# A change to a kernel

A Trainium2 kernel in Tile for eight cores. Each change is traced through the code before it is run; then its result is given, and at the end why.

## The inputs

From the reference program:

~~~python
kernel_name = 'mk_xattn_ffn_d1_seqx_r8_bc0f2d'
~~~

The reference program's inputs, by name, type and shape, before any split over the cores:

~~~text
x: bfloat16 [16, 128, 256]
ctx_2048: bfloat16 [16, 128, 256]
L0_xattn_time_decay: bfloat16 [256]
L0_xattn_time_first: bfloat16 [256]
L0_ffn_gate_w: bfloat16 [704, 256]
L0_ffn_up_w: bfloat16 [704, 256]
L0_ffn_down_w: bfloat16 [256, 704]
L0_ffn_gate_s: bfloat16 [704]
L0_ffn_up_s: bfloat16 [704]
L0_ffn_down_s: bfloat16 [256]
~~~

## The kernel

This version passes the check below.

~~~python
import concourse.bass as bass
import concourse.tile as tile
from concourse import mybir
from concourse.libnrt import (
    PhysicalAddress,
    get_dma_mask_from_physical,
    logical_to_physical_core_id,
)
BF = mybir.dt.bfloat16
F32 = mybir.dt.float32
ACTF = mybir.ActivationFunctionType
ALU = mybir.AluOpType
ET = mybir.EngineType
EPS = 1e-5
EH = float.fromhex("0x1.50p-17")
NS = 88
CN = [120, 120, 116, 116, 116, 116]
GROUPS = [(0, slice(1, 4)), (0, slice(4, 8)), (1, slice(1, 3)), (1, slice(4, 7)), (1, slice(3, 8, 4))]
CO = [0, 120, 240, 356, 472, 588]
def input_shard_spec():
    s = ("core_a", "core_b", "hbm")
    return {
        "x": (s, None, None),
        "ctx_2048": (s, None, None),
        "L0_ffn_gate_w": (s, None),
        "L0_ffn_up_w": (s, None),
        "L0_ffn_down_w": (s, None),
        "L0_ffn_gate_s": (s,),
        "L0_ffn_up_s": (s,),
        "L0_ffn_down_s": (s,),
    }
def kernel(tc, ins, outs):
    nc = tc.nc
    x, ctx = ins["x"], ins["ctx_2048"]
    td, tf = ins["L0_xattn_time_decay"], ins["L0_xattn_time_first"]
    gw, uw, dw = ins["L0_ffn_gate_w"], ins["L0_ffn_up_w"], ins["L0_ffn_down_w"]
    gs, us, ds = ins["L0_ffn_gate_s"], ins["L0_ffn_up_s"], ins["L0_ffn_down_s"]
    out = outs[0]
    ve, sc, gp, pe, sy = nc.vector, nc.scalar, nc.gpsimd, nc.tensor, nc.sync
    B2 = range(2)
    with (
        tc.sbuf_pool(name="sb", bufs=1) as sb,
        tc.psum_pool(name="ps", bufs=1) as ps,
        tc.manual_schedule(engines={ET.PE, ET.DVE, ET.Activation, ET.SP, ET.Pool}),
    ):
        def T(shape, dt, name):
            return sb.tile(shape, dt, name=name)
        xt = [T([128, 256], BF, f"xt{b}") for b in B2]
        ct = T([128, 2, 256], BF, "ct")
        gun = T([NS, 2, 256], BF, "gun")
        dn = T([32, 708], BF, "dn")
        tdc, tdr = T([128, 2], BF, "tdc"), T([1, 256], BF, "tdr")
        tfr, wrow = T([1, 256], BF, "tfr"), T([128, 256], F32, "wrow")
        selw = T([128, 128], F32, "selw")
        epsr, one = T([128, 128], BF, "epsr"), T([128, 128], BF, "one")
        gst, ust, dst_ = T([NS, 1], BF, "gst"), T([NS, 1], BF, "ust"), T([32, 1], BF, "dst")
        mineG, mineD = T([128, 4, NS], BF, "mineG"), T([120, 6 * 32], BF, "mineD")
        allG, allD = T([128, 4, 8, NS], BF, "allG"), T([120, 8, 6 * 32], BF, "allD")
        every = [T([128, 8, 256], BF, f"every{b}") for b in B2]
        mine = [T([128, 256], BF, f"mine{b}") for b in B2]
        I, negI = T([128, 128], BF, "I")[:], T([128, 128], BF, "negI")[:]
        sc.preload_act_table_set("natural_log_exp_and_others")
        sy.dma_start(out=xt[0][:], in_=x[0])
        sy.dma_start(out=xt[1][:], in_=x[1])
        gp.dma_start(out=tdr[:], in_=td[:].rearrange("(a c) -> a c", a=1))
        gp.dma_start(out=tfr[:], in_=tf[:].rearrange("(a c) -> a c", a=1))
        sy.dma_start(out=tdc[:], in_=td[:].rearrange("(a p) -> p a", p=128))
        sy.dma_start(out=ct[:], in_=ctx[:, :, :].rearrange("b p c -> p b c"))
        sy.dma_start(out=gun[:, 0, :], in_=gw[:, :])
        sy.dma_start(out=gun[:, 1, :], in_=uw[:, :])
        sy.dma_start(out=dn[:, 0:704], in_=dw[:, :])
        Z = T([128, 512], BF, "Z")
        ve.memset(Z[:], 0.0)
        ve.memset(I, 0.0)
        ve.memset(negI, 0.0)
        Cd, Co, Cm = (T([128, 128], BF, n) for n in ("Cd", "Co", "Cm"))
        ve.memset(wrow[:], 0.0)
        ve.memset(selw[:], 1.0)
        ve.memset(one[:], 1.0)
        ve.memset(epsr[:], 0.0)
        ve.memset(epsr[0:1, :], EH)
        ve.memset(epsr[32:33, :], 1e-5 - EH)
        ve.memset(Cd[:], -1.0 / 256)
        ve.memset(Co[:], -1.0 / 256)
        ve.memset(Cm[:], 1.0 / 256)
        gp.affine_select(out=I, in_=I, compare_op=ALU.not_equal, fill=1.0, base=0,
                         pattern=[[-1, 128]], channel_multiplier=1)
        gp.affine_select(out=negI, in_=negI, compare_op=ALU.not_equal, fill=-1.0, base=0,
                         pattern=[[-1, 128]], channel_multiplier=1)
        gp.dma_start(out=gst[:], in_=gs[:].rearrange("(p a) -> p a", a=1))
        gp.dma_start(out=ust[:], in_=us[:].rearrange("(p a) -> p a", a=1))
        gp.dma_start(out=dst_[:], in_=ds[:].rearrange("(p a) -> p a", a=1))
        epst, nhalf = T([128, 1], F32, "epst"), T([128, 1], F32, "nhalf")
        ve.memset(nhalf[:], -0.5)
        ve.memset(epst[:], EPS)
        At = [T([128, 2, 129], BF, f"At{b}") for b in B2]
        Bt = [T([128, 2, 129], BF, f"Bt{b}") for b in B2]
        Gv = [T([128, 2, 129], BF, f"Gv{b}") for b in B2]
        FG = [T([128, 2, 2, 129], F32, f"FG{b}") for b in B2]
        Pt = [T([128, 2, 129], BF, f"Pt{b}") for b in B2]
        Et = [T([128, 2, 128], BF, f"Et{b}") for b in B2]
        for b in B2:
            ve.memset(FG[b][:, :, :, 0:1], 0.0)
            ve.memset(Gv[b][:, :, 0:1], 0.0)
            ve.memset(Pt[b][:, :, 0:1], 0.0)
            ve.memset(Et[b][:, :, 0:1], 1.0)
        ve.memset(dn[:, 704:708], 0.0)
        I32 = T([128, 128], F32, "I32")
        ve.tensor_copy(out=I32[:], in_=I)
        wdec, negw = T([128, 2], F32, "wdec"), T([128, 2], F32, "negw")
        with tc.collective(replica_groups=[list(range(8))],
                           shared_outs=[allG[:], allD[:], every[0][:], every[1][:]],
                           sems=2 + len(GROUPS)) as cc:
            stt = {}
            def stats(src, nm):
                st, mv = T([128, 6], F32, f"st{nm}"), T([128, 2], F32, f"mv{nm}")
                ve.bn_stats(out=st[:], in_=src)
                stt[nm] = mv
                def aggr():
                    ve.bn_aggr(out=mv[:], in_=st[:])
                return aggr
            def rstd_act(nm):
                rs, mv = T([128, 1], F32, f"rs{nm}"), stt[nm]
                sc.activation(rs[:], mv[:, 1:2], ACTF.Ln, bias=epst[:, 0:1])
                sc.activation(rs[:], rs[:], ACTF.Exp, scale=-0.5)
                stt[nm + "r"] = rs
            def norm(src, dst, nm):
                ve.tensor_scalar(out=dst, in0=src, scalar1=stt[nm][:, 0:1], scalar2=stt[nm + "r"][:, 0:1],
                                 op0=ALU.subtract, op1=ALU.mult)
            def mm(o, l, r, start=False):
                pe.matmul(o, lhsT=l, rhs=r, start=start, stop=True, skip_group_check=True)
            kt = [T([128, 256], BF, f"kt{b}") for b in B2]
            vT = T([128, 2, 2, 128], BF, "vT")
            def bank(name, tag, shape=(128, 2, 2, 128), dt=F32):
                return ps.tile(list(shape), dt, name=name, tag=tag, bufs=1)
            names = []
            def busy(n, name="p6", w=256):
                t = bank(f"busy{len(names)}", name, (128, 512))
                names.append(t)
                for _ in range(n):
                    mm(t[:, 0:w], Z[:, 0:128], Z[:, 0:w], start=True)
            busy(5, "p3", 512)
            busy(2, "p3")
            XF = [[bank(f"X{b}{c}", t, (128, 2, 128)) for c, t in enumerate(ts)]
                  for b, ts in enumerate((("p0", "p1"), ("p3", "p6")))]
            XE = [bank("XE0", "p2"), bank("XE1", "p4")]
            def kTw(b, c, start):
                mm(XF[b][c][:, 1, :], kt[b][:, c * 128:(c + 1) * 128], negI, start=start)
            def kTu(b):
                for c in B2:
                    s = slice(c * 128, (c + 1) * 128)
                    mm(XE[b][:, 0, c, :], kt[b][:, s], negI, start=(c == 0))
                for c in B2:
                    mm(XE[b][:, 0, c, :], wrow[:, c * 128:(c + 1) * 128], selw[:])
            def vTr(b):
                vps = bank(f"vps{b}", ("p5", "p7")[b], (128, 2, 128), BF)
                for c in B2:
                    pe.transpose(vps[:, c, :], ct[:, b, c * 128:(c + 1) * 128], I)
                return vps
            def scanP(b, c):
                ve.tensor_tensor_scan(Pt[b][:, c, 1:129], XF[b][c][:, 1, :],
                                      negw[:, c:c + 1].to_broadcast([128, 128]), 1e38, ALU.min, ALU.subtract)
            def diffs(b, c):
                mm(XF[b][c][:, 0, :], I, Pt[b][:, c, 0:128])
                mm(XF[b][c][:, :, :], negI, Pt[b][:, c:c + 1, 1:129].to_broadcast([128, 2, 128]))
            def diffE(b):
                mm(XE[b][:, 0], negI, Pt[b][:, :, 0:128])
            Ev = [T([128, 2, 128], BF, f"Ev{b}") for b in B2]
            N = [T([128, 2, 128], BF, f"N{b}") for b in B2]
            R = [T([128, 2, 128], BF, f"R{b}") for b in B2]
            yT = [T([128, 2, 128], BF, f"yT{b}") for b in B2]
            def expFG(b, c):
                sc.activation(FG[b][:, :, c, 1:129], XF[b][c][:, :, :], ACTF.Exp, scale=-1.0,
                              bias=negw[:, c:c + 1])
            def expE(b):
                sc.activation(Et[b][:, :, 1:128], XE[b][:, 0, :, 1:128], ACTF.Exp, scale=-1.0)
            def gv(b, c):
                gp.tensor_mul(out=Gv[b][:, c, 1:129], in0=FG[b][:, 1, c, 1:129], in1=vT[:, b, c, :])
            def ev(b):
                gp.tensor_mul(out=Ev[b][:], in0=Et[b][:], in1=vT[:, b])
            def flat(ap):
                return ap.rearrange("p c t -> p (c t)")
            def scan(dst, d1, b):
                ve.tensor_tensor_scan(flat(dst[b][:]), flat(FG[b][:, 0]), flat(d1), 0.0, ALU.mult, ALU.add)
            def scanc(dst, d1, b, c):
                ve.tensor_tensor_scan(dst[b][:, c], FG[b][:, 0, c], d1[:, c], 0.0, ALU.mult, ALU.add)
            def den(b):
                mm(XE[b][:, 1], I, Et[b][:])
                mm(XE[b][:, 1], I, Bt[b][:, :, 0:128])
            def recip(b, step):
                if step == 0:
                    sc.activation(XE[b][:, 0], XE[b][:, 1], ACTF.Ln)
                else:
                    sc.activation(R[b][:], XE[b][:, 0], ACTF.Exp, scale=-1.0)
            def num(b):
                ve.tensor_tensor(out=N[b][:], in0=At[b][:, :, 0:128], in1=Ev[b][:], op=ALU.add)
            def yy(b):
                ve.tensor_tensor(out=yT[b][:], in0=N[b][:], in1=R[b][:], op=ALU.mult)
            hT = T([128, 2, 2, 128], BF, "hT")
            hd = T([128, 6, 2, 128], BF, "hd")
            xc = [T([128, 256], BF, f"xc{b}") for b in B2]
            sq = [T([128, 2, 128], BF, f"sq{b}") for b in B2]
            rT = [T([128, 1, 128], F32, f"rT{b}") for b in B2]
            ln, acc = [], [None, None]
            def centre_x(b):
                gp.tensor_tensor(out=xc[b][:], in0=xt[b][:], in1=stt[f"a{b}"][:, 0:1].to_broadcast([128, 256]),
                                 op=ALU.subtract)
            def ln_x(b):
                ln.append(bank(f"ln{b}", ("p0", "p1")[b], (128, 4, 128)))
                for c in B2:
                    mm(ln[b][:, c, :], xc[b][:, c * 128:(c + 1) * 128], I, start=(c == 0))
                if b == 0:
                    mm(ln[b][:, 2, :], epsr[:], one[:])
            def ln_y(b):
                for c in B2:
                    for d in B2:
                        mm(ln[b][:, d, :], (Cd if c == d else Co)[:], yT[b][:, c, :])
            def square(b):
                sc.activation(sq[b][:], ln[b][:, 0:2], ACTF.Square)
            def var(b):
                for c in B2:
                    mm(ln[b][:, 2, :], Cm[:], sq[b][:, c, :])
            def rstdT(b):
                sc.activation(ln[b][:, 3], ln[b][:, 2], ACTF.Ln)
                sc.activation(rT[b][:, 0], ln[b][:, 3], ACTF.Exp, scale=-0.5)
            rc1, rs1 = T([128, 2, 128], F32, "rc1"), T([128, 1], F32, "rs1")
            lnr = []
            def copy_rc():
                ve.tensor_copy(out=rc1[:], in_=ln[1][:, 0:2])
            def var_col():
                lnr.append(bank("lnr", "p4", (128, 2, 128)))
                for c in B2:
                    mm(lnr[0][:, 0, 0:1], sq[1][:, c, :], Cm[:, 0:1], start=(c == 0))
                ve.tensor_scalar(out=rs1[:], in0=lnr[0][:, 0, 0:1], scalar1=EPS, scalar2=None, op0=ALU.add)
                gp.tensor_tensor(out=rs1[:], in0=rs1[:], in1=nhalf[:], op=ALU.pow)
            def spread_r():
                mm(lnr[0][:, 1, :], rs1[:].to_broadcast([128, 128]), I32[:])
            def normT1():
                ve.tensor_tensor(out=hT[:, 1], in0=rc1[:], in1=lnr[0][:, 1:2, :].to_broadcast([128, 2, 128]),
                                 op=ALU.mult)
            def normT(b):
                ve.tensor_tensor(out=hT[:, b], in0=ln[b][:, 0:2], in1=rT[b][:].to_broadcast([128, 2, 128]),
                                 op=ALU.mult)
            def resid(b):
                acc[b] = bank(f"acc{b}", ("p5", "p7")[b], (128, 256))
                mm(acc[b][:], I, xt[b][:], start=True)
                for c in B2:
                    mm(acc[b][:, c * 128:(c + 1) * 128], yT[b][:, c, :], I)
            gflat = allG[:].rearrange("p g r k -> p g (r k)")
            gut = {}
            free = ["p2", "p3", "p6", "p0", "p1", "p2", "p3"]
            def gate_up(b, p, js=B2):
                n = CN[2 * p]
                gu = bank(f"gu{b}{p}{js[0]}", free.pop(0), (128, 2, len(js), 128))
                first = True
                for i, jj in enumerate(js):
                    o = CO[2 * p + jj]
                    gut[b, 2 * p + jj] = gu, i
                    for q in B2:
                        for c in B2:
                            mm(gu[0:n, q, i, :], gflat[:, 2 * q + c, o:o + n], hT[:, b, c, :], start=first)
                            first = False
            def silu(b, p, js=B2):
                n, w, j = CN[2 * p], len(js), 2 * p + js[0]
                gu, _ = gut[b, j]
                sg = sb.tile([128, w, 128], BF, name=f"sg{w}", bufs=3)
                sc.activation(sg[0:n], gu[0:n, 0], ACTF.Silu)
                ve.tensor_tensor(out=hd[0:n, j:j + w, b, :], in0=gu[0:n, 1], in1=sg[0:n], op=ALU.mult)
            def down(b, p):
                for jj in B2:
                    j = 2 * p + jj
                    n = CN[j]
                    mm(acc[b][:], hd[0:n, j, b, :], allD[0:n, :, j * 32:j * 32 + 32])
            dg = T([NS, 2, NS], BF, "dg")
            dd = T([32, 32], BF, "dd")
            a0 = stats(xt[0][:], "a0")
            a0()
            rstd_act("a0")
            a1 = stats(xt[1][:], "a1")
            sc.activation(wdec[:], tdc[:], ACTF.Exp)
            a1()
            sc.activation(wrow[0:1, :], tdr[:], ACTF.Exp)
            rstd_act("a1")
            ve.tensor_scalar(out=tfr[:], in0=tfr[:], scalar1=52.0, scalar2=None, op0=ALU.min)
            ve.tensor_scalar(out=negw[:], in0=wdec[:], scalar1=256.0, scalar2=-1.0, op0=ALU.min, op1=ALU.mult)
            norm(xt[0][:], kt[0][:], "a0")
            ve.scalar_tensor_tensor(out=wrow[0:1, :], in0=wrow[0:1, :], scalar=256.0, in1=tfr[:],
                                    op0=ALU.min, op1=ALU.subtract)
            norm(xt[1][:], kt[1][:], "a1")
            gp.affine_select(out=Cd[:], in_=Cd[:], compare_op=ALU.not_equal, fill=255.0 / 256, base=0,
                             pattern=[[-1, 128]], channel_multiplier=1)
            centre_x(0)
            for q, s in enumerate((gst, ust)):
                gp.tensor_mul(out=dg[:, q, :], in0=I[0:NS, 0:NS], in1=s[:].to_broadcast([NS, NS]))
            centre_x(1)
            vps0 = vTr(0)
            kTw(0, 0, True)
            kTw(0, 1, True)
            vps1 = vTr(1)
            kTw(1, 0, True)
            kTw(1, 1, True)
            sc.copy(out=vT[:, 0], in_=vps0[:])
            sc.copy(out=vT[:, 1], in_=vps1[:])
            scanP(0, 0)
            scanP(0, 1)
            diffs(0, 0)
            expFG(0, 0)
            gv(0, 0)
            scanP(1, 0)
            diffs(0, 1)
            expFG(0, 1)
            gv(0, 1)
            scanP(1, 1)
            diffs(1, 0)
            expFG(1, 0)
            kTu(0)
            diffE(0)
            expE(0)
            gv(1, 0)
            ev(0)
            diffs(1, 1)
            expFG(1, 1)
            gps = bank("gps", "p5", (128, 4, NS))
            for q in B2:
                for c in B2:
                    mm(gps[:, 2 * q + c, :], gun[:, q, c * 128:(c + 1) * 128], dg[:, q, :], start=(q + c == 0))
            sc.copy(out=mineG[:], in_=gps[:])
            gi = cc.remote_dma_broadcast_einops(allG[:], mineG[:], remote_sem=cc.sems[0], repeat="R p g k -> S p g R k")
            scanc(Bt, FG[0][:, 1], 0, 0)
            scanc(Bt, FG[0][:, 1], 0, 1)
            den(0)
            kTu(1)
            diffE(1)
            recip(0, 0)
            gv(1, 1)
            expE(1)
            recip(0, 1)
            scanc(Bt, FG[1][:, 1], 1, 0)
            ev(1)
            gp.tensor_mul(out=dd[:], in0=I[0:32, 0:32], in1=dst_[:].to_broadcast([32, 32]))
            ln_x(0)
            ln_x(1)
            scan(At, Gv[0][:], 0)
            scanc(Bt, FG[1][:, 1], 1, 1)
            den(1)
            recip(1, 0)
            num(0)
            yy(0)
            recip(1, 1)
            ln_y(0)
            scan(At, Gv[1][:], 1)
            square(0)
            num(1)
            yy(1)
            busy(1)
            dps = bank("dps", "p7", (128, 6, 32))
            for j in range(6):
                mm(dps[0:120, j, :], dn[:, CO[j]:CO[j] + 120], dd[:], start=(j == 0))
            sc.copy(out=mineD[:], in_=dps[0:120].rearrange("p j d -> p (j d)"))
            di = cc.remote_dma_broadcast_einops(allD[:], mineD[:], remote_sem=cc.sems[1], repeat="R p f -> S p R f")
            busy(2)
            var(0)
            resid(0)
            rstdT(0)
            ln_y(1)
            square(1)
            sc.preload_act_table_set("silu_and_others")
            busy(4)
            normT(0)
            var_col()
            copy_rc()
            cc.wait_inc(cc.sems[0], gi, acquire=[allG[:]])
            cc.wait_inc(cc.sems[1], di, acquire=[allD[:]])
            gate_up(0, 0)
            gate_up(0, 1)
            spread_r()
            gate_up(0, 2)
            resid(1)
            silu(0, 0)
            normT1()
            silu(0, 1)
            silu(0, 2)
            down(0, 0)
            gate_up(1, 0)
            down(0, 1)
            down(0, 2)
            silu(1, 0)
            gate_up(1, 1)
            sc.copy(out=mine[0][:], in_=acc[0][:])
            silu(1, 1)
            gate_up(1, 2, (0,))
            gate_up(1, 2, (1,))
            silu(1, 2, (0,))
            silu(1, 2, (1,))
            down(1, 0)
            down(1, 1)
            down(1, 2)
            sc.copy(out=mine[1][:], in_=acc[1][:])
            ov = out[:, :, :].rearrange("(r b) p c -> b p r c", b=2)
            for arm in tc.SwitchCoreId([ET.Pool, ET.SP], n=256):
                r = arm.logical % 8
                tgt = logical_to_physical_core_id(arm.logical - r, arm.node_id_4, trn_type="TRN2")
                pa = PhysicalAddress.from_phys(tgt, node_id=arm.node_id_4)
                if r == 0:
                    sy.dma_start(out=ov[0][:, 0:1, :], in_=mine[0][:].rearrange("p (a c) -> p a c", a=1))
                    for i, (b, g) in enumerate(GROUPS):
                        if i == 2:
                            sy.dma_start(out=ov[1][:, 0:1, :], in_=mine[1][:].rearrange("p (a c) -> p a c", a=1))
                        cc.wait_inc(cc.sems[2 + i], 8 * len(range(8)[g]), acquire=[every[b][:, g]])
                        sy.dma_start(out=ov[b][:, g, :], in_=every[b][:, g, :])
                    continue
                avail = get_dma_mask_from_physical(arm.pa.phys, tgt)
                engs = [e for e in range(16) if avail >> e & 1]
                mask = sum(1 << e for e in engs[:8])
                for b in B2:
                    sem = cc.sems[2 + [a == b and r in range(8)[g] for a, g in GROUPS].index(True)]
                    cc.remote_dma(every[b][:, r, :], mine[b][:], remote_sem=sem,
                                  pid=pa.pnc, routing_id=pa.rid, dma_engine_mask=mask)
~~~

## The check

Each version is built for the chip and then run in the instruction-level simulator with its race detector on. The run must end, and the outputs must be finite and agree with the reference within bounds. A version can fail by a data race, a semaphore race, a deadlock, NaN or inf, wrong values, a read of memory that it has not written, or a refusal by the build. The simulator fills memory that was never written with NaN and refuses most reads of bytes that still belong to an earlier tile. Tile gives a tile its slot at its first write; tiles of one tag take their slots in the order in which the code first writes them, while other ready work may be reordered; a deadlock over slots is found when the kernel is built.

## Change 1, to the kernel above

~~~diff
--- before.py
+++ after.py
@@ -107,6 +107,8 @@
         ve.memset(dn[:, 704:708], 0.0)
         I32 = T([128, 128], F32, "I32")
         ve.tensor_copy(out=I32[:], in_=I)
+        dcut = T([128, 1], BF, "dcut")
+        ve.memset(dcut[:], 5.5)
         wdec, negw = T([128, 2], F32, "wdec"), T([128, 2], F32, "negw")
         with tc.collective(replica_groups=[list(range(8))],
                            shared_outs=[allG[:], allD[:], every[0][:], every[1][:]],
@@ -140,7 +142,7 @@
                 for _ in range(n):
                     mm(t[:, 0:w], Z[:, 0:128], Z[:, 0:w], start=True)
             busy(5, "p3", 512)
-            busy(2, "p3")
+            busy(3, "p3")
             XF = [[bank(f"X{b}{c}", t, (128, 2, 128)) for c, t in enumerate(ts)]
                   for b, ts in enumerate((("p0", "p1"), ("p3", "p6")))]
             XE = [bank("XE0", "p2"), bank("XE1", "p4")]
@@ -148,8 +150,8 @@
                 mm(XF[b][c][:, 1, :], kt[b][:, c * 128:(c + 1) * 128], negI, start=start)
             def kTu(b):
                 for c in B2:
-                    s = slice(c * 128, (c + 1) * 128)
-                    mm(XE[b][:, 0, c, :], kt[b][:, s], negI, start=(c == 0))
+                    mm(XE[b][:, 0, c, :], kt[b][:, c * 128:(c + 1) * 128], negI, start=(c == 0))
+            def wE(b):
                 for c in B2:
                     mm(XE[b][:, 0, c, :], wrow[:, c * 128:(c + 1) * 128], selw[:])
             def vTr(b):
@@ -203,8 +205,12 @@
             rT = [T([128, 1, 128], F32, f"rT{b}") for b in B2]
             ln, acc = [], [None, None]
             def centre_x(b):
-                gp.tensor_tensor(out=xc[b][:], in0=xt[b][:], in1=stt[f"a{b}"][:, 0:1].to_broadcast([128, 256]),
-                                 op=ALU.subtract)
+                if b == 0:
+                    ve.tensor_scalar(out=xc[b][:], in0=xt[b][:], scalar1=stt[f"a{b}"][:, 0:1], scalar2=None,
+                                     op0=ALU.subtract)
+                else:
+                    gp.tensor_tensor(out=xc[b][:], in0=xt[b][:], in1=stt[f"a{b}"][:, 0:1].to_broadcast([128, 256]),
+                                     op=ALU.subtract)
             def ln_x(b):
                 ln.append(bank(f"ln{b}", ("p0", "p1")[b], (128, 4, 128)))
                 for c in B2:
@@ -277,25 +283,26 @@
             a0()
             rstd_act("a0")
             a1 = stats(xt[1][:], "a1")
+            gp.tensor_tensor(out=tdc[:], in0=tdc[:], in1=dcut[:].to_broadcast([128, 2]), op=ALU.min)
             sc.activation(wdec[:], tdc[:], ACTF.Exp)
+            ve.tensor_scalar(out=tdr[:], in0=tdr[:], scalar1=5.5, scalar2=None, op0=ALU.min)
             a1()
+            rstd_act("a1")
             sc.activation(wrow[0:1, :], tdr[:], ACTF.Exp)
-            rstd_act("a1")
+            norm(xt[0][:], kt[0][:], "a0")
+            centre_x(0)
+            ve.tensor_scalar(out=negw[:], in0=wdec[:], scalar1=-1.0, scalar2=None, op0=ALU.mult)
             ve.tensor_scalar(out=tfr[:], in0=tfr[:], scalar1=52.0, scalar2=None, op0=ALU.min)
-            ve.tensor_scalar(out=negw[:], in0=wdec[:], scalar1=256.0, scalar2=-1.0, op0=ALU.min, op1=ALU.mult)
-            norm(xt[0][:], kt[0][:], "a0")
-            ve.scalar_tensor_tensor(out=wrow[0:1, :], in0=wrow[0:1, :], scalar=256.0, in1=tfr[:],
-                                    op0=ALU.min, op1=ALU.subtract)
             norm(xt[1][:], kt[1][:], "a1")
             gp.affine_select(out=Cd[:], in_=Cd[:], compare_op=ALU.not_equal, fill=255.0 / 256, base=0,
                              pattern=[[-1, 128]], channel_multiplier=1)
-            centre_x(0)
             for q, s in enumerate((gst, ust)):
                 gp.tensor_mul(out=dg[:, q, :], in0=I[0:NS, 0:NS], in1=s[:].to_broadcast([NS, NS]))
-            centre_x(1)
+            gp.tensor_tensor(out=wrow[0:1, :], in0=wrow[0:1, :], in1=tfr[:], op=ALU.subtract)
             vps0 = vTr(0)
             kTw(0, 0, True)
             kTw(0, 1, True)
+            kTu(0)
             vps1 = vTr(1)
             kTw(1, 0, True)
             kTw(1, 1, True)
@@ -304,6 +311,7 @@
             scanP(0, 0)
             scanP(0, 1)
             diffs(0, 0)
+            kTu(1)
             expFG(0, 0)
             gv(0, 0)
             scanP(1, 0)
@@ -313,7 +321,7 @@
             scanP(1, 1)
             diffs(1, 0)
             expFG(1, 0)
-            kTu(0)
+            wE(0)
             diffE(0)
             expE(0)
             gv(1, 0)
@@ -329,7 +337,7 @@
             scanc(Bt, FG[0][:, 1], 0, 0)
             scanc(Bt, FG[0][:, 1], 0, 1)
             den(0)
-            kTu(1)
+            wE(1)
             diffE(1)
             recip(0, 0)
             gv(1, 1)
@@ -337,9 +345,9 @@
             recip(0, 1)
             scanc(Bt, FG[1][:, 1], 1, 0)
             ev(1)
+            centre_x(1)
             gp.tensor_mul(out=dd[:], in0=I[0:32, 0:32], in1=dst_[:].to_broadcast([32, 32]))
             ln_x(0)
-            ln_x(1)
             scan(At, Gv[0][:], 0)
             scanc(Bt, FG[1][:, 1], 1, 1)
             den(1)
@@ -362,6 +370,7 @@
             var(0)
             resid(0)
             rstdT(0)
+            ln_x(1)
             ln_y(1)
             square(1)
             sc.preload_act_table_set("silu_and_others")
~~~

### Trace

1. Hunks in diff order.
- New `dcut` [128,1] BF, memset to 5.5 on DVE.
- The second `busy` goes from 2 to 3 matmuls, tag p3.
- `kTu` loses its `wrow`/`selw` half, which becomes `wE`. Both write `XE[b][:, 0]`, p2 for b=0 and p4 for b=1.
- `centre_x(0)` moves from Pool to DVE; b=1 stays on Pool.
- `tdc` and `tdr` are clamped at 5.5 before Exp, replacing the 256 clamp after it. `negw` becomes a multiply by -1. The `wrow` subtraction moves to Pool, and `rstd_act("a1")` goes ahead of the `wrow` Exp.
- `kTu(0)` now follows `kTw(0, 1, True)`, and `kTu(1)` follows `diffs(0, 0)`. `wE(0)` and `wE(1)` take the old places.
- `centre_x(1)` goes after `ev(1)`, and `ln_x(1)` after `rstdT(0)`.

2. `dcut`: is it written before its read? `ve.memset(dcut[:], 5.5)` precedes the collective block. The reader is `gp.tensor_tensor(out=tdc[:], ..., in1=dcut[:].to_broadcast([128, 2]), op=ALU.min)`. Operands are SBUF only, [128,2] with [128,1] widened to 2, so Pool never meets PSUM. 5.5 is exact in bf16. Tile orders DVE before Pool, and the `tdc` DMA before Pool. The in-place result then feeds `sc.activation(wdec[:], tdc[:], ACTF.Exp)`, a tracked dependency. The added SBUF is a few bytes per partition.

3. Clamp values: does the meaning change? Old: min(exp(td), 256). New: exp(min(td, 5.5)), with exp(5.5) = 244.7. The two agree for td ≤ 5.5. Above that, w is 244.7 instead of something between there and 256, and a decay of exp(-244.7) is zero in fp32 just as exp(-256) is. The row and column forms use the same bound on the same bf16 data: `tdr` by DVE `scalar1=5.5`, `tdc` by `dcut`. So `negw` and `wrow` agree, and w cancels in E, where P at t-1 carries +w and `wrow` subtracts it. For td ≤ 5.5 nothing differs at all.

4. `wrow` path. `ve.memset(wrow[:], 0.0)` fills all 128 rows; ACT writes row 0 with Exp of the clamped `tdr`; Pool computes row 0 minus `tfr`. `tfr` was clamped by DVE at 52 earlier in the code than the Pool line. The matmul with `selw` of ones sums the rows, so only row 0 contributes: w - u, the same quantity as the old `scalar_tensor_tensor`, which gave min(w,256) - u. Both readers `wE(0)` and `wE(1)` come after the Pool write in code, so the dependency is a read after write.

5. Does the new engine order make a wait cycle? Pool: `tdc` min needs DVE's `dcut` and a DMA. ACT: `wdec` needs Pool; `rstd_act("a1")` needs DVE's `a1()`; the `wrow` Exp needs DVE's `tdr` min. DVE: `tdr` min needs only a DMA, `a1()` needs its own `bn_stats`, `norm(xt[0])` needs ACT's a0 rstd, `negw` needs ACT's `wdec`, `norm(xt[1])` needs a1 rstd. Pool's `wrow` subtraction needs ACT's Exp and DVE's `tfr` min. Every arrow points to something earlier in code, so there is no cycle.

6. Does splitting `kTu` break the accumulation? XE is (128,2,2,128) fp32 = 2048 B, one whole bank. `kTu(0)`: c=0 has `start=True`, clearing the written bits of the bank and overwriting columns 0-127; c=1 without start finds clear bits, overwrites 128-255 and sets them. Between that and `wE(0)` the PE writes `vps1` (p7) and X banks p0, p1, p3 and p6, plus XE1 in p4. None has a start in p2. The Trainium skill's PSUM page limits a start's clearing to its own bank and quadrants, so the partial sums stay. `wE(0)` then adds at both c, and `diffE(0)` adds -P. For b=1, from `kTu(1)` to `wE(1)`, writes go to p0, p1, p2, p3, p5 and p6 only. `den(b)` uses half 1 of the bank without start, after the clear: first matmul overwrites, second adds, unchanged.

7. Slots by tag. p2: XE0 is the first tile, then gu00, then gu12(0). p4: XE1, then `lnr`. No tile of these tags precedes XE0 or XE1, so the earlier first write waits on nothing. p3: busy(5), busy(3), X10, in that order; the third matmul writes the same 256 columns of the same tile with `start=True` from the zeroed `Z`. `kt[1]`, needed by `kTu(1)`, was already needed by `kTw(1, 0, True)`.

8. `centre_x(0)` on DVE: `tensor_scalar` with bf16 in0, fp32 [128,1] scalar from `mv`, `scalar2=None`, the form already used with `op0` alone. `stt["a0"]` is filled by `a0()` well before. `xc[0]` is read by `ln_x(0)` later.

9. Moved `ln_x(1)`. Is `ln[1]` used before it is appended? `ln_x(0)` appends index 0. Intervening uses are `ln_y(0)`, `square(0)`, `var(0)` and `rstdT(0)`, all b=0. Then `ln_x(1)` appends index 1 and `ln_y(1)` follows at once. p1's previous tile X01 has its last reader in `expFG(0, 1)`, long before; the next p1 tile is gu11, first written at `gate_up(1, 1)`, after `copy_rc()` has read `ln[1][:, 0:2]`. `ln_x(1)` starts at c=0 and covers both halves, so `ln_y(1)` adds to set bits. Column block 2 of ln1 is never read, since b=1 takes `var_col`.

10. `centre_x(1)` writes `xc[1]` on Pool after `ev(1)`; its only reader is `ln_x(1)`, later still. `xt[1]` and `stt["a1"]` are never overwritten, so the delay sees the same bytes. The matmuls wait on Pool through Tile.

11. Collectives: `gi`, `di`, the waits, and the final `SwitchCoreId` arms are untouched, and no send buffer changes its writer. `dg` still has its `gst`/`ust` muls before `gps`.

12. Weighing: the riskiest new access is the bank p2/p4 accumulation left open between `kTu` and `wE`, closed by `start=(c == 0)` being the sole start in either bank until `wE`. Next is the clamp moved before Exp, closed by the vanishing decay above 5.5. No fault was found; the forecast is that the version passes.

Verdict before the run: it passes the check (chance of passing: 90 in 100).

### Result

The version was refused by the build.

~~~text
AssertionError: tensor_tensor on nc.gpsimd: min with in0 dt.bfloat16, in1 dt.bfloat16 and out dt.bfloat16 has no Pool-engine datapath: with a floating-point out the Pool engine runs only pow, or add, subtract and mult on floating-point inputs (neuron-cc: NCC_IBIR766 "the Pool engine only supports pow/add/subtract/mult for float TensorTensor", or NCC_IXCG966 / NCC_IXCG083 when in0 is a 32- or 64-bit integer); use nc.vector.tensor_tensor
~~~

## Trying a fix

The message names a `tensor_tensor` on `nc.gpsimd` with `min` and bf16 for in0, in1 and out. The only such line is the one change 1 adds: `gp.tensor_tensor(out=tdc[:], in0=tdc[:], in1=dcut[:].to_broadcast([128, 2]), op=ALU.min)`. With a floating-point output, Pool's `tensor_tensor` runs only pow, add, subtract and mult, so the build refuses the instruction before any ordering matters. The printed Pool calls that remain use multiply, subtract or pow, including the new `wrow` subtraction. The repair keeps the clamp at 5.5 before Exp but issues it on DVE. DVE already clamps `tdr` that way with an immediate, so the same form serves `tdc`, and `dcut`, which existed only as the Pool operand, has no reader left and goes.

~~~diff
--- before.py
+++ after.py
@@ -108,6 +108,4 @@
         I32 = T([128, 128], F32, "I32")
         ve.tensor_copy(out=I32[:], in_=I)
-        dcut = T([128, 1], BF, "dcut")
-        ve.memset(dcut[:], 5.5)
         wdec, negw = T([128, 2], F32, "wdec"), T([128, 2], F32, "negw")
         with tc.collective(replica_groups=[list(range(8))],
@@ -284,5 +282,5 @@
             rstd_act("a0")
             a1 = stats(xt[1][:], "a1")
-            gp.tensor_tensor(out=tdc[:], in0=tdc[:], in1=dcut[:].to_broadcast([128, 2]), op=ALU.min)
+            ve.tensor_scalar(out=tdc[:], in0=tdc[:], scalar1=5.5, scalar2=None, op0=ALU.min)
             sc.activation(wdec[:], tdc[:], ACTF.Exp)
             ve.tensor_scalar(out=tdr[:], in0=tdr[:], scalar1=5.5, scalar2=None, op0=ALU.min)
~~~

The refused Pool instruction is gone, and its replacement has the form of the accepted DVE clamp on `tfr`. On DVE it waits only for the `tdc` load, and ACT's `wdec` Exp follows it, so no wait cycle appears. What the refusal may have hidden is the Pool subtraction of bf16 `tfr` from fp32 `wrow`, or the accumulation left open between `kTu` and `wE`. Mixed dtypes already pass in `centre_x`, and no other start touches those banks. Chance of passing: 90 in 100.

The patched version passed the check.

The pass confirms that DVE accepts the `min` on `tdc` and that no second fault hid behind the refusal; the patched version was not run on a chip. The patch cures the fault for the check and keeps the clamp at 5.5 before Exp. It gives up only the placing of that clamp on Pool. In the cause, "The printed Pool calls that remain use multiply, subtract or pow" is too wide: `gp.affine_select` uses `ALU.not_equal`. It holds for Pool's arithmetic calls. "No other start touches those banks" holds only while the sums between `kTu` and `wE` are open: `gate_up` later starts in p2 and `var_col` in p4.

## Why change 1 failed

The rule comes from the message: a `tensor_tensor` with a floating-point out whose operation and dtypes Pool cannot run is refused, even where the memory and shape of its operands are legal. Before the change the bound on the decay was taken after Exp, by `ALU.min` inside `ve.tensor_scalar` for `negw` and `ve.scalar_tensor_tensor` for `wrow`, both on the Vector engine, so no Pool instruction needed a minimum.

On a chip. The build refuses this version, so no program exists and nothing reaches a chip.

The trace in hindsight. Step 2 went wrong. It quoted the deciding line, `op=ALU.min` included, and closed legality with "Operands are SBUF only, [128,2] with [128,1] widened to 2, so Pool never meets PSUM." Memory and shape were tested; whether Pool has a float `min` was assumed. The printed code gave a warning: every Pool `tensor_tensor` in the passing kernel uses subtract or pow, its other Pool arithmetic is `tensor_mul`, and every `ALU.min` stands in a `ve.` call. This was the only new operation and engine pairing in the diff.

Step 7 also lists p3 short: by `free`, gu01 and gu12 with js (1,) follow X10 there; its lists for p2 and p4 hold. Step 6 wrongly counts p0 among the banks written from `kTu(1)` to `wE(1)`: `diffs(0, 0)`, which writes p0, comes before `kTu(1)`, and `ln_x(0)` comes after `wE(1)`. Neither slip bears on the result.

To carry over. When a change puts an elementwise operation on Pool, check the ALU operation itself against the dtypes, not only memory and shape: by the message, a Pool `tensor_tensor` with a floating-point out allows only pow, or add, subtract and mult on floating-point inputs.
